# A change to a kernel

A Trainium2 kernel in raw Bass for eight cores. Each change is traced through the code before it is run; then its result is given, and at the end why.

## The inputs

From the reference program:

~~~python
kernel_name = 'mk_conv_seq_d1_conv_nchw192_8aa788'
_drawn_inputs = setup_inputs
def setup_inputs(seed: int = 0):
    np.random.seed(seed)
    _w = jnp.asarray
    def _rec_inputs():
        import jax
        import jax.numpy as jnp
        _gk = jax.random.key(seed)
        x = -0.0001538 + 1 * jax.random.normal(jax.random.fold_in(_gk, 1), (8, 192, 64, 64), jnp.float32)
        return x
    x = _rec_inputs()
    def _L0_conv_setup():
        import jax, jax.numpy as jnp
        import numpy as np
        LATENT = 96
        RDK = LATENT ** 0.5
        key = jax.random.key(seed)
        k1, k2, k3, k4, k5 = jax.random.split(key, 5)
        B, C, H, W = (8, 192, 64, 64)
        x = jax.random.normal(k1, (B, C, H, W), dtype=jnp.float32)
        Wt = jax.random.normal(k2, (3 * LATENT, C), dtype=jnp.float32) * 0.05
        bt = jax.random.normal(k3, (3 * LATENT,), dtype=jnp.float32) * 0.05
        Wd = jax.random.normal(k4, (C, LATENT), dtype=jnp.float32) * 0.05
        bd = jax.random.normal(k5, (C,), dtype=jnp.float32) * 0.05
        return {'x': x, 'Wt': Wt, 'bt': bt, 'Wd': Wd, 'bd': bd}
    _L0_conv_all = _L0_conv_setup()
    _L0_conv_in = {k: v for k, v in _L0_conv_all.items() if k in ('Wt', 'bt', 'Wd', 'bd', )}
    del _L0_conv_all
    return {
        "x": x,
        "L0_conv_Wt": _L0_conv_in["Wt"],
        "L0_conv_bt": _L0_conv_in["bt"],
        "L0_conv_Wd": _L0_conv_in["Wd"],
        "L0_conv_bd": _L0_conv_in["bd"],
    }
def setup_inputs(seed=0):
    import zlib
    import numpy as np
    out = dict(_drawn_inputs(seed))
    spreads = {}
    factors = {'L0_conv_Wt': 4.226}
    for name, (base, spread) in spreads.items():
        noise = np.random.default_rng([zlib.crc32(name.encode()), seed]).standard_normal(out[name].shape)
        drawn = base * np.exp(spread * noise) if base else spread * noise
        out[name] = jnp.asarray(drawn.astype(out[name].dtype))
    for name, factor in factors.items():
        out[name] = (out[name] * factor).astype(out[name].dtype)
    return out
~~~

## The kernel

This version passes the check below. Parts that the changes do not touch are left out, as marked.

~~~python
from contextlib import ExitStack
import numpy as np
import concourse.bass as bass
import concourse.mybir as mybir
from concourse.bass_utils import run_bass_kernel_spmd
F32 = mybir.dt.float32
F32R = mybir.dt.float32r
F16 = mybir.dt.float16
I32 = mybir.dt.int32
ALU = mybir.AluOpType
ACT = mybir.ActivationFunctionType
AX = mybir.AxisListType
P = 128
CHUNK = 512
def attention_conv_kernel(nc, x, x_parts, w_parts, wd, identity, out):
    C, N = x.shape
    L = wd.shape[0] - 1
    W3 = 3 * L
    R = C - P
    BIAS_LO = R + 32
    RB = BIAS_LO + 1
    HALVES = 2
    CH = C // HALVES
    CHUNKS = N // CHUNK
# ... lines 25 to 29 left out
    HALF = CHUNK // 2
# ... lines 31 to 38 left out
    LS = L + 2
# ... lines 40 to 42 left out
    S_RING = 3
    M_RING = 2
    P_RING = 5
    LAG = 2
    FIRST_QBS = (0, 2, 5, CHUNKS)
    FIRST = len(FIRST_QBS) - 1
    PASSES = [(0, KT * a, KT * b) for a, b in zip(FIRST_QBS, FIRST_QBS[1:])] + [(c, 0, QT) for c in range(1, CHUNKS)]
    LAST_PASS = len(PASSES) - 1
    BASE = [sum(end - first for _, first, end in PASSES[:p]) for p in range(len(PASSES) + 1)]
# ... lines 52 to 73 stand in the diff
    early = [(p, n) for p in range(1, FIRST) for n in range(BASE[p + 1] - BASE[p])] + [(FIRST, n) for n in range(MAXES)]
    early = early[EARLY_MAXES:]
    early_pairs = [(p, r) for p in range(FIRST) for r in range(0, BASE[p + 1] - BASE[p], 2)][:-AHEAD]
    for i, (p, r) in enumerate(early_pairs):
        MAX_AT[p][r] = early[i * len(early) // len(early_pairs):(i + 1) * len(early) // len(early_pairs)]
    for p in range(FIRST - 1, LAST_PASS - 1):
        end = BASE[p + 1] - BASE[p]
        for i in range(QT // 2):
            at = (p, end - 2 * AHEAD + 2 * i) if i < AHEAD else (p + 1, 2 * (i - AHEAD))
# ... lines 83 to 93 left out
    with ctx:
# ... lines 95 to 98 left out
        def sem(name):
            return ctx.enter_context(nc.semaphore(name))
        x_stage = sb("x_stage", [P, CHUNKS, 2, CHUNK])
        x_hi = sb("x_hi", [P, CHUNKS, 2, CHUNK], F32R)
        x_lo = sb("x_lo", [P, CHUNKS, 2, CHUNK], F32R)
        w_in = sb("w_in", [P, 3, W3])
        wd_in = sb("wd_in", [L + 1, C])
        wa_hi = sb("wa_hi", [P, W3], F32R)
        wa_lo = sb("wa_lo", [P, W3], F32R)
        wb_mix = sb("wb_mix", [P, W3], F32R)
        wb_bias = sb("wb_bias", [RB, W3], F32R)
# ... lines 110 to 126 left out
        q_hi = sb("q_hi", [LS, N], F16)
        q_lo = sb("q_lo", [L, N], F16)
        k_hi = sb("k_hi", [LS, N + (FIRST - 1) * CHUNK], F16)
        k_lo = sb("k_lo", [L, N], F16)
        v_all = sb("v_all", [L, N])
        v_ops = sb("v_ops", [P, QT, V2 + 1], F16)
        v_copied = sb("v_copied", [P, KT, L])
        copied = sb("copied", [L, 3, CHUNK])
# ... lines 135 to 142 left out
        acc_sb = sb("acc_sb", [P, KT, V2])
        inverse = sb("inverse", [P, KT])
        att = sb("att", [P, KT, L + 1])
        att_hi = sb("att_hi", [L + 1, CHUNK], F32R)
        att_lo = sb("att_lo", [L + 1, CHUNK], F32R)
        y_sb = sb("y_sb", [CH, HALVES, CHUNK])
        p_full = x_stage[:, CHUNKS - 1, :, :]
        wa_in, wb_in, bias_in = (w_in[:, i, :] for i in range(3))
        s_bank = [bank(f"s_bank{i}") for i in range(S_RING)]
# ... lines 152 to 158 stand in the diff
        wa_landed = sem("wa_landed")
        wb_landed = sem("wb_landed")
        bias_landed = sem("bias_landed")
        wd_landed = sem("wd_landed")
        ident_in = sem("ident_in")
        bias_rows = sem("bias_rows")
        x_ones_set = sem("x_ones_set")
        columns_set = sem("columns_set")
        w_hi_done = sem("w_hi_done")
        w_lo_done = sem("w_lo_done")
        x_in = [[sem(f"x_in{part}_{j}") for j in range(CHUNKS)] for part in range(2)]
        x_hi_done = sem("x_hi_done")
        xa_lo_done = sem("xa_lo_done")
        xb_lo_done = sem("xb_lo_done")
        x_max_done = sem("x_max_done")
        row_const_set = sem("row_const_set")
        q_rows_in = sem("q_rows_in")
        stat_done = sem("stat_done")
# ... lines 177 to 184 stand in the diff
        tile_hi_done = sem("tile_hi_done")
        tile_lo_done = sem("tile_lo_done")
        tile_copied = sem("tile_copied")
        copy_lo_done = sem("copy_lo_done")
        v_turned = sem("v_turned")
        v_hi_done = sem("v_hi_done")
        v_copy_done = sem("v_copy_done")
        v_lo_done = sem("v_lo_done")
        wd_scaled = sem("wd_scaled")
# ... lines 194 to 198 left out
        max_rows_done = sem("max_rows_done")
# ... lines 200 to 236 left out
        S_SCALE_KNOWN = 9
        V_POWER_KNOWN = 10
        def half_cols(a):
            return slice(a * HALF, (a + 1) * HALF)
        def end_sums(s, c0, c1):
            return acc_bank[s // 2][:, (s % 2) * ACC_STRIDE + c0:(s % 2) * ACC_STRIDE + c1]
        def cols(j):
            return slice(j * CHUNK, (j + 1) * CHUNK)
        def pass_cols(p):
# ... lines 246 to 255 stand in the diff
            if u < FROM_PSUM:
                eng.wait_ge(tile_lo_done, u + 1)
            else:
                eng.wait_ge(copy_lo_done, u - FROM_PSUM + 1)
        def wait_s_free(eng, g):
            if g in POOL_LO:
                eng.wait_ge(p_done, g + 1)
            else:
                eng.wait_ge(p_lo_done, g + 1 - sum(h <= g for h in POOL_LO))
        def wait_p_lo(eng, g):
            if g in POOL_LO:
                eng.wait_ge(pool_lo_done, POOL_LO.index(g) + 1)
            else:
                eng.wait_ge(p_lo_done, g + 1 - sum(h <= g for h in POOL_LO))
        def wait_y_free(eng, kind, i):
            at = Y_USES.index((kind, i))
            if at == 0:
                eng.wait_ge(scale_step, 3)
            elif Y_USES[at - 1][0] == "v":
                eng.wait_ge(v_copy_done, Y_USES[at - 1][1] + 1)
            elif Y_USES[at - 1][0] == "f":
                eng.wait_ge(factor_done, 1)
            else:
                eng.wait_ge(tile_copied, QK.index(Y_USES[at - 1]) - FROM_PSUM + 1)
        block = ctx.enter_context(nc.Block())
        @block.sync
        def _(sp):
            def load_x(j):
                for part in range(2):
                    sp.dma_start(x_stage[:, j, part, :], x_parts[:, part, cols(j)]).then_inc(x_in[part][j], 16)
            def move_max_rows(p):
                sp.wait_ge(max_rows_done, 2 * p + 2)
                for r in range(2):
                    row = k_hi[L + r:L + r + 1, pass_cols(p)].rearrange("o (p t) -> o p t", t=KT)
                    sp.dma_start(row, max_rows[:, r, :]).then_inc(max_row_in, 16)
            def load_x_res(c):
                if c >= 1:
                    sp.wait_ge(y_out, 16 * HALVES * c)
                sp.dma_start(y_sb[:, :, :], x_view[:, :, cols(c)]).then_inc(x_res_in, 16)
            def store_y(c):
                for h in range(HALVES):
                    sp.wait_ge(y_done, HALVES * c + h + 1)
                    sp.dma_start(y_view[:, h, cols(c)], y_sb[:, h, :]).then_inc(y_out, 16)
            sp.dma_start(w_in[:, 0, :], w_parts[:, 0, :]).then_inc(wa_landed, 16)
            for j in range(CHUNKS):
# ... lines 301 to 303 left out
                if j == 4:
                    sp.wait_ge(row_const_set, 1)
                    rows = q_hi[L:LS, :].rearrange("r (j n) -> r j n", n=CHUNK)
# ... lines 307 to 309 left out
            sp.wait_ge(tile_hi_done, 1)
            for p in range(1, FIRST):
                sp.dma_start(k_hi[0:L, pass_cols(p)], k_hi[0:L, pass_cols(0)]).then_inc(keys_again, 16)
# ... lines 313 to 322 left out
            for n, a in enumerate(END_ORDER):
# ... lines 324 to 329 left out
        def _(pool):
# ... lines 331 to 333 left out
            pool.wait_ge(columns_set, 2)
            nc.gpsimd.memset(stats[:, 2:3], LEAST).then_inc(columns_set, 1)
            pool.wait_ge(columns_set, 3)
            nc.gpsimd.memset(x_lo[R:RB, :, 1, :].bitcast(F32), 1.0).then_inc(x_ones_set, 1)
            pool.wait_ge(x_ones_set, 1)
            nc.gpsimd.memset(v_ops[:, :, L:L + 1], 1.0).then_inc(columns_set, 1)
            pool.wait_ge(columns_set, 4)
            nc.gpsimd.memset(minus_row[L:LS, :], -2.0 ** ROW_LOG).then_inc(columns_set, 1)
            pool.wait_ge(columns_set, 5)
# ... lines 343 to 349 stand in the diff
            def copy_lo(kind, i):
# ... lines 351 to 357 stand in the diff
            def copied_v_lo(i):
                tiles = slice(i * KT, (i + 1) * KT)
                pool.wait_ge(v_copy_done, i + 1)
                nc.gpsimd.tensor_tensor(v_ops[:, tiles, L + 1:V2], v_copied[:, :, :], v_ops[:, tiles, 0:L],
                                        ALU.subtract).then_inc(v_lo_done, 1)
            def pool_lo(g):
                n = POOL_LO.index(g)
                pool.wait_ge(p_done, g + 1)
                nc.gpsimd.tensor_tensor(p_lo[:, g % P_RING, :], p_full[:, n % 2, :], p_hi[:, g % P_RING, :],
                                        ALU.subtract).then_inc(pool_lo_done, 1)
            def first_parts(p):
                for half in range(2):
                    pool.wait_ge(acc_out[half], p + 1)
# ... lines 371 to 376 stand in the diff
            for g in range(4):
                pool_lo(g)
            copied_v_lo(2)
# ... lines 380 to 393 stand in the diff
            nc.gpsimd.tensor_tensor(wd_in[0:L, :], wd_in[0:L, :], v_power[0:L, :].broadcast_to([L, C]), ALU.mult)\
# ... lines 395 to 400 stand in the diff
                                    acc_first[:, :, :, 0:L + 1].rearrange("p f s v -> p (f s) v"),
                                    first_factor[:, :].unsqueeze(2).broadcast_to([P, (FIRST - 1) * KT, L + 1]),
                                    ALU.mult).then_inc(first_joined, 1)
            pool.wait_ge(wd_scaled, 1)
            pool.wait_ge(wd_hi_done, 1)
            nc.gpsimd.tensor_tensor(wd_lo[:, :], wd_in[:, :], wd_hi[:, :], ALU.subtract).then_inc(wd_done, 1)
            copy_lo("k", 3)
            for c in range(CHUNKS - 1):
                if c == 1:
                    for i in range(4, CHUNKS):
                        copy_lo("k", i)
# ... lines 412 to 426 left out
                                        inverse[:, :].unsqueeze(2).broadcast_to([P, KT, L + 1]), ALU.mult)\
                    .then_inc(att_done, 1)
        @block.tensor
        def _(pe):
            def max_product(p, n):
                number = MAX_BASE[p] + n
                kt, qb = n % KT, PASSES[p][1] // KT + n // KT
                if p < FIRST and kt == 0:
                    pe.wait_ge(tile_hi_done, QK.index(("q", qb)) + 1)
# ... lines 436 to 480 stand in the diff
                pe.wait_ge(stat_done, 3)
                nc.tensor.transpose(y_bank[:, 0:P], stats[:, :], ident[:, :]).then_inc(stat_turned, 1)
            def spread_stats():
                pe.wait_ge(scale_step, 2)
# ... lines 485 to 491 stand in the diff
                    last = nc.tensor.transpose(y_bank[:, t * L:(t + 1) * L], v_all[:, q], ident[0:L, 0:L])
                last.then_inc(v_turned, 1)
            def first_drop():
                wait_y_free(pe, "f", 0)
                for n in range((FIRST - 1) * KT):
                    for p, sign in ((FIRST - 1, q_hi[L:LS, 0:1]), (n // KT, minus_row[L:LS, :])):
                        keys = slice(pass_cols(p).start + n % KT * P, pass_cols(p).start + (n % KT + 1) * P)
                        last = nc.tensor.matmul(y_bank[:, n:n + 1], k_hi[L:LS, keys], sign, start=p == FIRST - 1,
                                                stop=p < FIRST - 1)
                last.then_inc(factor_made, 1)
            def lo_scores(g):
                p = PASS_OF[g]
                c, first, _ = PASSES[p]
                t = first + g - BASE[p]
# ... lines 506 to 516 left out
                dst = s_bank[g % S_RING][:, :]
                nc.tensor.matmul(dst, q_hi[0:L, q], k_lo[:, cols(c)], start=True, stop=False)
                nc.tensor.matmul(dst, q_lo[:, q], k_hi[0:L, pass_cols(p)], start=False, stop=False)
            def hi_scores(g):
# ... lines 521 to 528 left out
                dst = s_bank[g % S_RING][:, :]
                nc.tensor.matmul(dst, q_hi[:, q], k_hi[:, pass_cols(p)], start=False, stop=True).then_inc(s_made, 1)
            def last_scores():
# ... lines 532 to 535 left out
                for a in END_ORDER:
                    dst = end_s_bank[a][:, 0:HALF]
                    lo = slice(c * CHUNK + a * HALF, c * CHUNK + (a + 1) * HALF)
                    hi = slice(k_at.start + a * HALF, k_at.start + (a + 1) * HALF)
                    nc.tensor.matmul(dst, q_hi[0:L, q], k_lo[:, lo], start=True, stop=False)
                    nc.tensor.matmul(dst, q_lo[:, q], k_hi[0:L, hi], start=False, stop=False)
                    nc.tensor.matmul(dst, q_hi[:, q], k_hi[:, hi], start=False, stop=True).then_inc(end_s_made, 1)
            def key_sums(g, s):
# ... lines 544 to 549 left out
                lo = (p_lo, L + 1)
                for part, (parts, width) in enumerate((hi, lo) if starts else (lo, hi)):
                    last = nc.tensor.matmul(acc_bank[s // 2][:, a:a + width], parts[:, g % P_RING, k],
                                            v_ops[:, t, 0:width], start=(starts and s % 2 == 0 and part == 0),
                                            stop=(stops and s % 2 == 1 and part == 1), skip_group_check=True)
                return last
            def add_pv(g):
                p = PASS_OF[g]
                t = PASSES[p][1] + g - BASE[p]
# ... lines 559 to 565 stand in the diff
                wait_p_lo(pe, g)
                for s in range(KT):
                    last = key_sums(g, s)
                last.then_inc(pv_done, 1)
            def add_last_pv():
                for n, a in enumerate(END_ORDER):
                    pe.wait_ge(end_p_lo_done, n + 1)
                    for s in range(2 * a, 2 * a + 2):
                        last = key_sums(TILES - 1, s)
                    last.then_inc(end_pv_done, 1)
            def turn_att(c):
                pe.wait_ge(att_done, c + 1)
                if c == 0:
                    pe.wait_ge(tile_copied, len(QK) - FROM_PSUM)
# ... lines 580 to 584 left out
            def project(c, h):
                if h == 0:
                    pe.wait_ge(att_lo_done, c + 1)
                    if c == 0:
                        pe.wait_ge(wd_done, 1)
                else:
                    pe.wait_ge(y_done, HALVES * c + h)
                s = slice(h * CH, (h + 1) * CH)
                o = y_bank[0:CH, :]
# ... lines 594 to 622 stand in the diff
                scored = [g0, g0 + 1]
                if g0 >= TILES - 4:
                    scored = [*scored, TILES - 1, TILES - 2] if g0 == TILES - 4 else []
                for g in scored:
                    r = g - BASE[p]
                    if g == TILES - 1:
                        last_scores()
                        continue
                    lo_scores(g)
                    hi_scores(g)
                    for of, n in maxima_at(p, r)[0]:
                        max_product(of, n)
                    if (p, r) in Y_AT:
                        kind, i = Y_AT[p, r]
                        if kind == "v":
                            turn_v(i)
                        else:
                            make_tile(kind, i)
                    if (p, r) == FACTOR_AT:
                        first_drop()
                    if p >= FIRST:
                        if r == TURN_AT[p]:
                            turn_att(p - FIRST)
                        if r in PROJECT_AT[p]:
                            project(p - FIRST, PROJECT_AT[p].index(r))
                for g in (g0, g0 + 1):
                    if g >= LAG:
                        add_pv(g - LAG)
                    for of, n in maxima_at(p, g - BASE[p])[1]:
                        max_product(of, n)
# ... lines 653 to 655 left out
            for n, a in enumerate(END_ORDER):
# ... lines 657 to 661 left out
            for n, a in enumerate(END_ORDER):
# ... lines 663 to 669 left out
                    pe.wait_ge(end_lo_done, n + 1)
                    for o, s in group:
                        nc.tensor.matmul(o, wd_hi[:, s], att_lo[:, half_cols(a)], start=False, stop=True)\
                            .then_inc(end_made, 1)
        @block.scalar
        def _(act):
            exp_scale = nc.scalar.alloc_register("exp_scale")
            half_scale = nc.scalar.alloc_register("half_scale")
            v_half_scale = nc.scalar.alloc_register("v_half_scale")
# ... lines 679 to 687 stand in the diff
                dst = q_hi[0:L, cols(i)] if kind == "q" else k_hi[0:L, max_cols(i + FIRST - 1)]
# ... lines 689 to 710 stand in the diff
                if i == 0:
                    act.wait_ge(scale_step, V_HALVES_KNOWN)
                    nc.scalar.reg_load(v_half_scale, v_to_half[0:1, 0:1].bitcast(I32))
                scale = v_half_scale
                nc.scalar.activation(v_ops[:, i * KT:(i + 1) * KT, 0:L], src, ACT.Copy, scale=scale)\
                    .then_inc(v_hi_done, 1)
                if i >= 1:
                    act.wait_ge(v_lo_done, i)
                nc.scalar.activation(v_copied[:, :, :], src, ACT.Copy, scale=scale).then_inc(v_copy_done, 1)
            def acc_to_sbuf(p):
# ... lines 721 to 723 left out
                dst = acc_sb if p >= FIRST - 1 else acc_first[:, p, :, :]
                nc.scalar.activation(dst[:, 0:2, :],
                                     acc_bank[0][:, :].rearrange("p (s v) -> p s v", s=2)[:, :, 0:V2], ACT.Copy)\
                    .then_inc(acc_out[0], 1)
            def turned_att_hi(c):
# ... lines 729 to 731 left out
                nc.scalar.activation(att_hi[:, :], y_bank[0:L + 1, :], ACT.Copy).then_inc(att_hi_done, 1)
            def exponentials(g):
# ... lines 734 to 736 left out
                s = s_bank[g % S_RING][:, :]
                nc.scalar.activation(p_hi[:, g % P_RING, :], s, ACT.Exp, bias=P_SHIFT, scale=exp_scale)
                if g in POOL_LO:
                    n = POOL_LO.index(g)
# ... lines 741 to 745 left out
                nc.scalar.activation(full, s, ACT.Exp, bias=P_SHIFT, scale=exp_scale).then_inc(p_done, 1)
            def last_exponentials():
                g = TILES - 1
                act.wait_ge(pv_done, g - P_RING + 1)
                for n, a in enumerate(END_ORDER):
                    act.wait_ge(end_s_made, n + 1)
                    s = end_s_bank[a][:, 0:HALF]
                    nc.scalar.activation(p_hi[:, g % P_RING, half_cols(a)], s, ACT.Exp, bias=P_SHIFT, scale=exp_scale)
                    nc.scalar.activation(s, s, ACT.Exp, bias=P_SHIFT, scale=exp_scale).then_inc(end_p_done, 1)
            nc.scalar.dma_start(w_in[:, 1, :], w_parts[:, 1, :]).then_inc(wb_landed, 16)
            nc.scalar.dma_start(w_in[R:RB, 2, :], w_parts[R:RB, 2, :]).then_inc(bias_landed, 16)
            act.wait_ge(columns_set, 1)
            nc.scalar.activation(warm[:, :], ones[:, 0:1], ACT.Exp)
            act.wait_ge(wa_landed, 16)
# ... lines 760 to 790 stand in the diff
            act.wait_ge(xb_lo_done, CHUNKS)
            for g in range(TILES):
                p = PASS_OF[g]
                r = g - BASE[p]
                if g == TILES - 1:
                    last_exponentials()
                else:
                    exponentials(g)
                if r == LAG - 1 and p >= 1:
                    acc_to_sbuf(p - 1)
                if (p, r) in Y_AT:
                    kind, i = Y_AT[p, r]
                    if kind == "v":
                        turned_v_hi(i)
# ... lines 805 to 813 stand in the diff
                        .then_inc(factor_done, 1)
                if (p, r) == WD_AT:
                    act.wait_ge(wd_scaled, 1)
                    nc.scalar.activation(wd_hi[:, :], wd_in[:, :], ACT.Copy).then_inc(wd_hi_done, 1)
                if p >= FIRST and r == TURN_AT[p]:
                    turned_att_hi(p - FIRST)
            act.wait_ge(att_turned, CHUNKS - 1)
            act.wait_ge(end_inverse_done, 2)
            for s in range(2 * END_ORDER[1], 2 * END_ORDER[1] + 2):
                nc.scalar.activation(att[:, s, :], end_sums(s, 0, L + 1), ACT.Copy, scale=inverse[:, s:s + 1])\
                    .then_inc(end_scaled_2, 1)
            act.wait_ge(y_made, HALVES * (CHUNKS - 1))
            for n, a in enumerate(END_ORDER):
                act.wait_ge(end_turned, n + 1)
                nc.scalar.activation(att_hi[:, half_cols(a)], end_turn_bank[a][0:L + 1, 0:HALF], ACT.Copy)\
                    .then_inc(end_hi_done, 1)
        @block.vector
        def _(dve):
            def take_max(p, n):
                number = MAX_BASE[p] + n
                kt, qb = n % KT, PASSES[p][1] // KT + n // KT
                dve.wait_ge(max_made, number + 1)
                nc.vector.tensor_reduce(part_max[:, kt, qb:qb + 1], m_bank[number % M_RING][:, :], axis=AX.X,
# ... lines 837 to 841 left out
            def split_max(p):
# ... lines 843 to 845 left out
                nc.vector.tensor_scalar(max_rows[:, 0, :], neg_max[:, :], 2.0 ** -ROW_LOG, None, ALU.mult)\
                    .then_inc(max_rows_done, 1)
                dve.wait_ge(max_rows_done, 2 * p + 1)
                nc.vector.scalar_tensor_tensor(max_rows[:, 1, :], neg_max[:, :], 2.0 ** -ROW_LOG,
                                               max_rows[:, 0, :], ALU.mult, ALU.subtract).then_inc(max_rows_done, 1)
            def take_due(p, of, n):
                take_max(of, n)
                if p < FIRST and MAX_BASE[of] + n + 1 == MAX_BASE[of + 1]:
                    join_max(of)
                    split_max(of)
            def x_maximum(j):
                for part in range(2):
                    dve.wait_ge(x_in[part][j], 16)
                nc.vector.tensor_reduce(x_part_max[:, j:j + 1], x_stage[:, j, :, :], axis=AX.XY, op=ALU.max,
                                        apply_absolute_value=True).then_inc(x_max_done, 1)
            def weight_bounds():
# ... lines 862 to 865 left out
                nc.vector.tensor_reduce(stats[R:RB, 2:3], bias_in[R:RB, :], axis=AX.X, op=ALU.max,
                                        apply_absolute_value=True).then_inc(stat_done, 1)
            def xb_lo(j):
                dve.wait_ge(x_hi_done, 2 * j + 2)
                nc.vector.tensor_tensor(x_lo[0:R, j, 1, :], x_stage[0:R, j, 1, :], x_hi[0:R, j, 1, :], ALU.subtract)\
                    .then_inc(xb_lo_done, 1)
            def x_all_maximum():
                dve.wait_ge(x_max_done, CHUNKS)
# ... lines 874 to 899 left out
            def held_lo(kind, i):
                u = QK.index((kind, i))
                hi, lo = (q_hi, q_lo) if kind == "q" else (k_hi, k_lo)
                dve.wait_ge(tile_hi_done, u + 1)
                nc.vector.scalar_tensor_tensor(lo[:, cols(i)], tile_bank(kind, i)[0:L, :],
                                               to_half[0:L, :], hi[0:L, cols(i)], ALU.mult,
                                               ALU.subtract).then_inc(tile_lo_done, 1)
            def acc_to_sbuf(p):
# ... lines 908 to 910 left out
                dst = acc_sb if p >= FIRST - 1 else acc_first[:, p, :, :]
                nc.vector.tensor_copy(dst[:, 2:4, :],
                                      acc_bank[1][:, :].rearrange("p (s v) -> p s v", s=2)[:, :, 0:V2])\
# ... lines 914 to 930 left out
            def lo_exponentials(g):
                dve.wait_ge(p_done, g + 1)
                nc.vector.tensor_tensor(p_lo[:, g % P_RING, :], s_bank[g % S_RING][:, :], p_hi[:, g % P_RING, :],
                                        ALU.subtract).then_inc(p_lo_done, 1)
            def last_lo_exponentials():
                g = TILES - 1
                for n, a in enumerate(END_ORDER):
# ... lines 938 to 940 left out
            nc.vector.memset(wb_bias[R:BIAS_LO, :].bitcast(F32), 0.0).then_inc(bias_rows, 1)
            dve.wait_ge(w_hi_done, 1)
            nc.vector.tensor_tensor(wa_lo[:, :], wa_in, wa_hi[:, :], ALU.subtract).then_inc(w_lo_done, 1)
            dve.wait_ge(wb_landed, 16)
            dve.wait_ge(bias_rows, 1)
            nc.vector.tensor_copy(wb_bias[0:R, :], wb_in[0:R, :]).then_inc(bias_rows, 1)
            dve.wait_ge(bias_landed, 16)
            for row in (R, BIAS_LO):
                nc.vector.tensor_copy(wb_bias[row:row + 1, :], bias_in[row:row + 1, :]).then_inc(bias_rows, 1)
            dve.wait_ge(w_hi_done, 2)
            nc.vector.tensor_tensor(wb_mix[R:P, :], wb_in[R:P, :], wb_mix[R:P, :], ALU.subtract).then_inc(w_lo_done, 1)
            dve.wait_ge(bias_rows, 4)
# ... lines 953 to 968 stand in the diff
            held_lo("k", 0)
            for n in range(4, KT * FIRST_QBS[1]):
                take_max(0, n)
            join_max(0)
            split_max(0)
            held_lo("q", 0)
            held_lo("q", 1)
            for n in range(EARLY_MAXES):
                take_max(1, n)
            for g in range(TILES):
# ... lines 979 to 981 left out
                for of, n in due[1:3] if r % 2 else due[0:1]:
                    take_due(p, of, n)
# ... lines 984 to 987 left out
                elif g not in POOL_LO:
                    lo_exponentials(g)
                if r % 2:
                    for of, n in due[3:]:
                        take_due(p, of, n)
# ... lines 993 to 995 left out
                if p >= FIRST:
# ... lines 997 to 1000 left out
                    if r in PROJECT_AT[p]:
                        add_x(p - FIRST, PROJECT_AT[p].index(r))
            dve.wait_ge(att_done, CHUNKS - 1)
            for n, a in enumerate(END_ORDER):
                dve.wait_ge(end_pv_done, n + 1)
                sums = acc_bank[a][:, :].rearrange("p (s v) -> p s v", s=2)[:, :, L]
# ... lines 1007 to 1011 left out
            for n, a in enumerate(END_ORDER):
# ... lines 1013 to 1019 left out
            for n, a in enumerate(END_ORDER):
# ... lines 1021 to 1024 left out
            for n, a in enumerate(END_ORDER):
# ... lines 1026 to 1029 left out
def build_program(C, N, L):
    nc = bass.Bass("TRN2", target_bir_lowering=False)
    shapes = {"x": [C, N], "x_parts": [P, 2, N], "w_parts": [P, 3, 3 * L], "wd": [L + 1, C], "identity": [P, P]}
    args = [nc.dram_tensor(n, s, F32, kind="ExternalInput").ap() for n, s in shapes.items()]
    out = nc.dram_tensor("y", [C, N], F32, kind="ExternalOutput").ap()
# ... lines 1035 to 1053 left out
~~~

## The check

Each version is built for the chip and then run in the instruction-level simulator with its race detector on. The run must end, and the outputs must be finite and agree with the reference within bounds. A version can fail by a data race, a semaphore race, a deadlock, NaN or inf, wrong values, a read of memory that it has not written, or a refusal by the build. The simulator fills memory that was never written with NaN and refuses most reads of bytes that still belong to an earlier tile. The race detector takes semaphore waits and drains, with what follows from them, as order. Queue order serves between TensorE's matmuls and transposes, except in the row-tile case below; on another engine it does not order a compute instruction's write after an earlier compute instruction's read, whatever the distance. It also counts as data races, when nothing orders them, two engines on one PSUM bank and 32-partition quadrant, reads included; two matmuls from different row tiles of one tiling mode into one bank and quadrant; and two Pool instructions in which different Q7 cores both read or both write the same 16 partitions, the cores being counted from each operand's start partition. A wait on an engine's compute instruction covers its earlier compute instructions. Most reads of SBUF or PSUM bytes last written under another tensor's name are refused, padding included.

## Change 1, to the kernel above

~~~diff
--- before.py
+++ after.py
@@ -52,22 +52,25 @@
     TILES = BASE[-1]
     MAX_BASE = [b for b in BASE]
     PASS_OF = [p for p, (_, first, end) in enumerate(PASSES) for _ in range(first, end)]
-    QK = [(name[0], int(name[1:])) for name in "k0 q0 q1 q2 q3 q4 k1 q5 q6 q7 k2 k3 k4 k5 k6 k7".split()]
+    QK = [(name[0], int(name[1:])) for name in "k0 q0 q1 q2 q3 q4 q5 q6 q7 k1 k2 k3 k4 k5 k6 k7".split()]
     FROM_PSUM = 3
-    FIRST_RAW = 2
-    RAWS = CHUNKS - FIRST_RAW
-    TILES_MADE = [(name[0], int(name[1:])) for name in "k0 q0 q1 k1 k2 k3 k4 k5 k6 k7".split()]
-    TILE_BANK = {"k0": "s0", "q0": "s1", "q1": "s2", "q2": "a0", "q3": "a1", "q4": "a0", "q5": "a1", "q6": "a0",
-                 "q7": "a1"}
-    Y_USES = [(name[0], int(name[1:])) for name in "v0 v1 k1 v2 v3 v4 v5 k2 v6 v7 f0 k3 k4 k5 k6 k7".split()]
+    RAW = [(name[0], int(name[1:])) for name in "v0 v1 q2 v2 q3 v3 q4 v4 q5 v5 k1 k2 q6 v6 q7 v7 k3 k4".split()]
+    RAW_BANK = "m0 m1 a0 m0 a1 m1 a0 m0 a1 m1 a0 a1 a0 a1 a0 a1 a0 a1".split()
+    TILES_MADE = [(name[0], int(name[1:])) for name in "k0 q0 q1 k5 k6 k7".split()]
+    TILE_BANK = {"k0": "s0", "q0": "s1", "q1": "s2"}
+    BY_BANK = [[u for u, name in enumerate(RAW_BANK) if name == of] for of in ("m0", "m1", "a0", "a1")]
+    RAW_HEIR = {u: users[n - 1] for users in BY_BANK for n, u in enumerate(users) if n}
+    Y_USES = [(name[0], int(name[1:])) for name in "v0 v1 v2 v3 v4 v5 v6 v7 f0 k5 k6 k7".split()]
     Y_AT = {(0, 2): ("v", 2), (0, 6): ("v", 3),
-            (1, 1): ("v", 4), (1, 4): ("v", 5), (1, 7): ("k", 2), (1, 10): ("v", 6),
-            (2, 1): ("v", 7), (2, 9): ("k", 3),
-            (3, 2): ("k", 4), (3, 7): ("k", 5), (3, 12): ("k", 6), (3, 17): ("k", 7)}
+            (1, 1): ("v", 4), (1, 5): ("v", 5), (1, 9): ("v", 6),
+            (2, 1): ("v", 7),
+            (3, 6): ("k", 5), (3, 11): ("k", 6), (3, 16): ("k", 7)}
     FACTOR_AT = (2, 3)
     WD_AT = (2, 6)
-    RAW_HI_AT = {(0, 1): 5, (0, 3): 6, (0, 5): 7}
-    RAW_COPY_AT = {(1, 0): 5, (1, 2): 6, (1, 5): 7}
+    RAW_HI_AT = {(0, 0): ("q", 5), (0, 2): ("q", 6), (0, 4): ("q", 7), (0, 6): ("k", 1), (2, 3): ("k", 2),
+                 (2, 8): ("k", 3), (3, 2): ("k", 4)}
+    RAW_COPY_AT = {(1, 0): ("q", 5), (1, 2): ("q", 6), (1, 4): ("q", 7), (1, 7): ("k", 1), (2, 4): ("k", 2),
+                   (2, 9): ("k", 3), (3, 3): ("k", 4)}
     EARLY_MAXES = 4
     AHEAD = 2
     MAX_AT = [{} for _ in PASSES]
@@ -152,7 +155,8 @@
         acc_bank = [bank(f"acc_bank{i}") for i in range(2)]
         y_bank = bank("y_bank")
         m_bank = [bank(f"m_bank{i}") for i in range(M_RING)]
-        by_name = {"s0": s_bank[0], "s1": s_bank[1], "s2": s_bank[2], "a0": acc_bank[0], "a1": acc_bank[1]}
+        by_name = {"s0": s_bank[0], "s1": s_bank[1], "s2": s_bank[2], "a0": acc_bank[0], "a1": acc_bank[1],
+                   "m0": m_bank[0], "m1": m_bank[1]}
         end_s_bank = m_bank
         end_turn_bank = [y_bank, m_bank[0]]
         end_y_bank = [s_bank[0:2], [s_bank[2], m_bank[1]]]
@@ -177,8 +181,6 @@
         stat_turned = sem("stat_turned")
         stat_spread = sem("stat_spread")
         scale_step = sem("scale_step")
-        v_made = sem("v_made")
-        v_out = sem("v_out")
         tile_made = sem("tile_made")
         raw_made = sem("raw_made")
         raw_out = sem("raw_out")
@@ -246,10 +248,14 @@
             return cols(p)
         def max_cols(p):
             return cols(0 if p < FIRST else p)
-        def raw_q(i):
-            return x_stage[0:L, i - FIRST_RAW, 0, :]
+        def raw(kind, i):
+            if kind == "v":
+                return v_all[:, cols(i)]
+            return x_stage[0:L, i - 2, 0, :] if kind == "q" else x_stage[0:L, i - 1, 1, :]
         def tile_bank(kind, i):
             name = f"{kind}{i}"
+            if (kind, i) in RAW:
+                return by_name[RAW_BANK[RAW.index((kind, i))]]
             return by_name[TILE_BANK[name]] if name in TILE_BANK else y_bank
         def wait_qk(eng, kind, i):
             u = QK.index((kind, i))
@@ -343,7 +349,7 @@
             for j in range(CHUNKS):
                 pool.wait_ge(x_hi_done, 2 * j + 1)
                 if j >= 1:
-                    pool.wait_ge(xb_lo_done, min(j + 1, CHUNKS - 2))
+                    pool.wait_ge(xb_lo_done, j + 1)
                 nc.gpsimd.tensor_tensor(x_lo[:, j, 0, :], x_stage[:, j, 0, :], x_hi[:, j, 0, :], ALU.subtract)\
                     .then_inc(xa_lo_done, 1)
             pool.wait_ge(xa_lo_done, CHUNKS)
@@ -351,7 +357,7 @@
                 n = QK.index((kind, i)) - FROM_PSUM
                 hi, lo = (q_hi, q_lo) if kind == "q" else (k_hi, k_lo)
                 at = max_cols(i + FIRST - 1) if kind == "k" else cols(i)
-                src = raw_q(i) if kind == "q" else copied[:, (i - 1) % 3, :]
+                src = raw(kind, i) if (kind, i) in RAW else copied[:, i - 5, :]
                 pool.wait_ge(tile_copied, n + 1)
                 nc.gpsimd.tensor_tensor(lo[:, cols(i)], src, hi[0:L, at], ALU.subtract)\
                     .then_inc(copy_lo_done, 1)
@@ -371,6 +377,7 @@
                 nc.gpsimd.tensor_tensor(acc_first[:, p, :, 0:L], acc_first[:, p, :, 0:L], acc_first[:, p, :, L + 1:V2],
                                         ALU.add).then_inc(first_joined, 1)
             copied_v_lo(0)
+            pool.wait_ge(max_rows_done, 2)
             for i in range(2, 5):
                 copy_lo("q", i)
             copied_v_lo(1)
@@ -380,14 +387,13 @@
             for g in range(4, 8):
                 pool_lo(g)
             copied_v_lo(3)
+            first_parts(0)
+            copy_lo("q", 5)
+            copied_v_lo(4)
+            copy_lo("q", 6)
+            copy_lo("q", 7)
+            copied_v_lo(5)
             copy_lo("k", 1)
-            first_parts(0)
-            copied_v_lo(4)
-            copy_lo("q", 5)
-            copy_lo("q", 6)
-            copied_v_lo(5)
-            copy_lo("q", 7)
-            copy_lo("k", 2)
             copied_v_lo(6)
             pool.wait_ge(wd_landed, 16)
             pool.wait_ge(scale_step, V_POWER_KNOWN)
@@ -395,6 +401,7 @@
                 .then_inc(wd_scaled, 1)
             first_parts(1)
             copied_v_lo(7)
+            copy_lo("k", 2)
             pool.wait_ge(first_joined, FIRST - 1)
             pool.wait_ge(factor_done, 1)
             nc.gpsimd.tensor_tensor(acc_first[:, :, :, 0:L + 1].rearrange("p f s v -> p (f s) v"),
@@ -436,45 +443,45 @@
                 if p >= FIRST and n == 0:
                     pe.wait_ge(tile_hi_done, QK.index(("k", p - FIRST + 1)) + 1)
                 if number < M_RING:
-                    pe.wait_ge(v_out, CHUNKS - M_RING + number + 1)
+                    pe.wait_ge(raw_out, BY_BANK[number][-1] + 1)
                 else:
                     pe.wait_ge(max_taken, number - M_RING + 1)
                 k = k_hi[0:L, max_cols(p)].rearrange("l (p t) -> l t p", t=KT)
                 nc.tensor.matmul(m_bank[number % M_RING][:, :], k[:, kt, :], q_hi[0:L, cols(qb)],
                                  start=True, stop=True).then_inc(max_made, 1)
-            def tile_out(kind, i):
-                return (m_bank[i % M_RING] if kind == "v" else tile_bank(kind, i))[0:L, :]
-            def make_tile(kind, i):
+            def make_tile(kind, i, begin=0, end=5):
                 s = slice(KINDS.index(kind) * L, (KINDS.index(kind) + 1) * L)
                 first = (kind, i) == ("k", 0)
-                o = tile_out(kind, i)
-                if kind == "v":
-                    if i >= M_RING:
-                        pe.wait_ge(v_out, i - M_RING + 1)
-                else:
-                    if kind == "k" and i >= 1:
+                o = tile_bank(kind, i)[0:L, :]
+                if begin == 0:
+                    if (kind, i) in RAW:
+                        if RAW.index((kind, i)) in RAW_HEIR:
+                            pe.wait_ge(raw_out, RAW_HEIR[RAW.index((kind, i))] + 1)
+                    elif (kind, i) in Y_USES:
                         wait_y_free(pe, kind, i)
-                    elif kind == "q" and i >= FIRST_RAW + 2:
-                        pe.wait_ge(raw_out, i - 2 - FIRST_RAW + 1)
-                if first:
-                    pe.wait_ge(w_hi_done, 1)
-                pe.wait_ge(x_hi_done, 2 * i + 1)
-                nc.tensor.matmul(o, wa_hi[:, s], x_hi[:, i, 0, :], start=True, stop=False)
-                if first:
-                    pe.wait_ge(w_lo_done, 1)
-                nc.tensor.matmul(o, wa_lo[:, s], x_hi[:, i, 0, :], start=False, stop=False)
-                if first:
-                    pe.wait_ge(w_lo_done, 2)
-                pe.wait_ge(x_hi_done, 2 * i + 2)
-                nc.tensor.matmul(o, wb_mix[:, s], x_hi[:, i, 1, :], start=False, stop=False)
-                if first:
-                    pe.wait_ge(w_lo_done, 3)
-                    pe.wait_ge(x_ones_set, 1)
-                pe.wait_ge(xb_lo_done, i + 1)
-                nc.tensor.matmul(o, wb_bias[:, s], x_lo[0:RB, i, 1, :], start=False, stop=False)
-                pe.wait_ge(xa_lo_done, i + 1)
-                nc.tensor.matmul(o, wa_hi[:, s], x_lo[:, i, 0, :], start=False, stop=True)\
-                    .then_inc(v_made if kind == "v" else raw_made if kind == "q" and i >= FIRST_RAW else tile_made, 1)
+                    if first:
+                        pe.wait_ge(w_hi_done, 1)
+                    pe.wait_ge(x_hi_done, 2 * i + 1)
+                    nc.tensor.matmul(o, wa_hi[:, s], x_hi[:, i, 0, :], start=True, stop=False)
+                if begin <= 1 < end:
+                    if first:
+                        pe.wait_ge(w_lo_done, 1)
+                    nc.tensor.matmul(o, wa_lo[:, s], x_hi[:, i, 0, :], start=False, stop=False)
+                if begin <= 2 < end:
+                    if first:
+                        pe.wait_ge(w_lo_done, 2)
+                    pe.wait_ge(x_hi_done, 2 * i + 2)
+                    nc.tensor.matmul(o, wb_mix[:, s], x_hi[:, i, 1, :], start=False, stop=False)
+                if begin <= 3 < end:
+                    if first:
+                        pe.wait_ge(w_lo_done, 3)
+                        pe.wait_ge(x_ones_set, 1)
+                    pe.wait_ge(xb_lo_done, i + 1)
+                    nc.tensor.matmul(o, wb_bias[:, s], x_lo[0:RB, i, 1, :], start=False, stop=False)
+                if end == 5:
+                    pe.wait_ge(xa_lo_done, i + 1)
+                    nc.tensor.matmul(o, wa_hi[:, s], x_lo[:, i, 0, :], start=False, stop=True)\
+                        .then_inc(raw_made if (kind, i) in RAW else tile_made, 1)
             def turn_stats():
                 pe.wait_ge(ident_in, 16)
                 pe.wait_ge(columns_set, 3)
@@ -485,7 +492,7 @@
                 nc.tensor.matmul(y_bank[:, P:P + 3], ones[:, :], stat_diag[:, :], start=True, stop=True)\
                     .then_inc(stat_spread, 1)
             def turn_v(i):
-                pe.wait_ge(v_out, i + 1)
+                pe.wait_ge(raw_out, RAW.index(("v", i)) + 1)
                 wait_y_free(pe, "v", i)
                 for t in range(KT):
                     q = slice(i * CHUNK + t * P, i * CHUNK + (t + 1) * P)
@@ -559,7 +566,7 @@
                 if p < FIRST and t % KT == 0:
                     pe.wait_ge(v_lo_done, t // KT + 1)
                 if g == 0:
-                    pe.wait_ge(raw_out, RAWS)
+                    pe.wait_ge(raw_out, len(RAW))
                 if g == BASE[p] and p >= 1:
                     for half in range(2):
                         pe.wait_ge(acc_out[half], p)
@@ -594,29 +601,37 @@
                 nc.tensor.matmul(o, wd_hi[:, s], att_hi[:, :], start=True, stop=False)
                 nc.tensor.matmul(o, wd_lo[:, s], att_hi[:, :], start=False, stop=False)
                 nc.tensor.matmul(o, wd_hi[:, s], att_lo[:, :], start=False, stop=True).then_inc(y_made, 1)
-            make_tile("k", 0)
-            make_tile("q", 0)
-            make_tile("v", 0)
-            make_tile("q", 1)
-            for i in range(1, CHUNKS - 2):
-                make_tile("v", i)
-                make_tile("q", i + 1)
+            for kind, i in (("k", 0), ("q", 0), ("v", 0), ("q", 1), ("v", 1), ("q", 2), ("v", 2), ("q", 3), ("v", 3),
+                            ("q", 4), ("v", 4), ("q", 5), ("v", 5), ("k", 1)):
+                make_tile(kind, i)
             turn_stats()
+            make_tile("k", 2)
             spread_stats()
-            make_tile("v", CHUNKS - 2)
-            make_tile("q", CHUNKS - 1)
-            make_tile("v", CHUNKS - 1)
+            make_tile("q", 6)
+            make_tile("v", 6)
             max_product(0, 0)
             max_product(0, 1)
+            make_tile("q", 7, 0, 2)
+            max_product(0, 2)
+            make_tile("q", 7, 2, 4)
+            max_product(0, 3)
+            make_tile("q", 7, 4, 5)
             turn_v(0)
-            for n in range(2, 5):
-                max_product(0, n)
+            max_product(0, 4)
+            make_tile("v", 7, 0, 2)
+            max_product(0, 5)
+            make_tile("v", 7, 2, 4)
+            max_product(0, 6)
+            make_tile("v", 7, 4, 5)
+            make_tile("k", 3, 0, 1)
+            max_product(0, 7)
+            make_tile("k", 3, 1, 3)
+            max_product(1, 0)
+            make_tile("k", 3, 3, 5)
+            max_product(1, 1)
+            make_tile("k", 4)
             turn_v(1)
-            for n in range(5, 8):
-                max_product(0, n)
-            max_product(1, 0)
-            make_tile("k", 1)
-            for n in range(1, EARLY_MAXES):
+            for n in range(2, EARLY_MAXES):
                 max_product(1, n)
             for g0 in range(0, TILES, 2):
                 p = PASS_OF[g0]
@@ -679,9 +694,6 @@
             def split_x(j, part):
                 act.wait_ge(x_in[part][j], 16)
                 nc.scalar.activation(x_hi[:, j, part, :], x_stage[:, j, part, :], ACT.Copy).then_inc(x_hi_done, 1)
-            def v_to_sbuf(i):
-                act.wait_ge(v_made, i + 1)
-                nc.scalar.activation(v_all[:, cols(i)], m_bank[i % M_RING][0:L, :], ACT.Copy).then_inc(v_out, 1)
             def tile_hi(kind, i):
                 act.wait_ge(tile_made, TILES_MADE.index((kind, i)) + 1)
                 src = tile_bank(kind, i)[0:L, :]
@@ -689,22 +701,23 @@
                 scale = half_scale
                 nc.scalar.activation(dst, src, ACT.Copy, scale=scale).then_inc(tile_hi_done, 1)
                 if QK.index((kind, i)) >= FROM_PSUM:
-                    if i >= 4:
-                        act.wait_ge(copy_lo_done, QK.index(("k", i - 3)) - FROM_PSUM + 1)
-                    nc.scalar.activation(copied[:, (i - 1) % 3, :], src, ACT.Copy, scale=scale)\
-                        .then_inc(tile_copied, 1)
-            def raw_to_sbuf(i):
-                act.wait_ge(raw_made, i - FIRST_RAW + 1)
-                act.wait_ge(xa_lo_done, i - FIRST_RAW + 1)
-                act.wait_ge(x_max_done, i - FIRST_RAW + 1)
-                nc.scalar.activation(raw_q(i), tile_bank("q", i)[0:L, :], ACT.Copy).then_inc(raw_out, 1)
-            def raw_hi(i):
-                act.wait_ge(raw_out, i - FIRST_RAW + 1)
-                nc.scalar.activation(q_hi[0:L, cols(i)], raw_q(i), ACT.Copy, scale=half_scale)\
-                    .then_inc(tile_hi_done, 1)
-            def raw_copy(i):
-                act.wait_ge(tile_hi_done, QK.index(("q", i)) + 1)
-                nc.scalar.activation(raw_q(i), raw_q(i), ACT.Copy, scale=half_scale).then_inc(tile_copied, 1)
+                    nc.scalar.activation(copied[:, i - 5, :], src, ACT.Copy, scale=scale).then_inc(tile_copied, 1)
+            def raw_to_sbuf(kind, i):
+                act.wait_ge(raw_made, RAW.index((kind, i)) + 1)
+                if kind == "q":
+                    act.wait_ge(xa_lo_done, i - 1)
+                    act.wait_ge(x_max_done, i - 1)
+                if kind == "k":
+                    act.wait_ge(xb_lo_done, i)
+                    act.wait_ge(x_max_done, i)
+                nc.scalar.activation(raw(kind, i), tile_bank(kind, i)[0:L, :], ACT.Copy).then_inc(raw_out, 1)
+            def raw_hi(kind, i):
+                act.wait_ge(raw_out, RAW.index((kind, i)) + 1)
+                dst = q_hi[0:L, cols(i)] if kind == "q" else k_hi[0:L, max_cols(i + FIRST - 1)]
+                nc.scalar.activation(dst, raw(kind, i), ACT.Copy, scale=half_scale).then_inc(tile_hi_done, 1)
+            def raw_copy(kind, i):
+                act.wait_ge(tile_hi_done, QK.index((kind, i)) + 1)
+                nc.scalar.activation(raw(kind, i), raw(kind, i), ACT.Copy, scale=half_scale).then_inc(tile_copied, 1)
             def turned_v_hi(i):
                 act.wait_ge(v_turned, i + 1)
                 src = y_bank[:, 0:KT * L].rearrange("p (t l) -> p t l", t=KT)
@@ -760,31 +773,32 @@
             nc.scalar.activation(wa_hi[:, :], wa_in, ACT.Copy).then_inc(w_hi_done, 1)
             act.wait_ge(wb_landed, 16)
             nc.scalar.activation(wb_mix[:, :], wb_in, ACT.Copy).then_inc(w_hi_done, 1)
-            for part in range(2):
-                split_x(0, part)
-            for j in range(1, CHUNKS):
+            for j in range(CHUNKS):
                 for part in range(2):
                     split_x(j, part)
-                if j >= 2:
-                    v_to_sbuf(j - 2)
-                if j - 1 >= FIRST_RAW:
-                    raw_to_sbuf(j - 1)
-            v_to_sbuf(CHUNKS - 2)
-            raw_to_sbuf(CHUNKS - 1)
+                if j >= 3:
+                    raw_to_sbuf(*RAW[j - 3])
+            for kind, i in RAW[CHUNKS - 3:RAW.index(("k", 2))]:
+                raw_to_sbuf(kind, i)
             act.wait_ge(scale_step, HALVES_KNOWN)
             nc.scalar.reg_load(half_scale, to_half[0:1, 0:1].bitcast(I32))
             tile_hi("k", 0)
             tile_hi("q", 0)
-            v_to_sbuf(CHUNKS - 1)
+            raw_to_sbuf("k", 2)
+            raw_to_sbuf("q", 6)
             tile_hi("q", 1)
-            raw_hi(2)
+            raw_to_sbuf("v", 6)
+            raw_hi("q", 2)
+            raw_hi("q", 3)
             turned_v_hi(0)
-            raw_hi(3)
-            raw_hi(4)
+            raw_to_sbuf("q", 7)
+            raw_hi("q", 4)
+            raw_to_sbuf("v", 7)
+            for i in range(2, 5):
+                raw_copy("q", i)
+            raw_to_sbuf("k", 3)
+            raw_to_sbuf("k", 4)
             turned_v_hi(1)
-            for i in range(2, 5):
-                raw_copy(i)
-            tile_hi("k", 1)
             act.wait_ge(scale_step, S_SCALE_KNOWN)
             nc.scalar.reg_load(exp_scale, s_scale[0:1, 0:1].bitcast(I32))
             act.wait_ge(xa_lo_done, CHUNKS)
@@ -805,9 +819,9 @@
                     else:
                         tile_hi(kind, i)
                 if (p, r) in RAW_HI_AT:
-                    raw_hi(RAW_HI_AT[p, r])
+                    raw_hi(*RAW_HI_AT[p, r])
                 if (p, r) in RAW_COPY_AT:
-                    raw_copy(RAW_COPY_AT[p, r])
+                    raw_copy(*RAW_COPY_AT[p, r])
                 if (p, r) == FACTOR_AT:
                     act.wait_ge(factor_made, 1)
                     nc.scalar.activation(first_factor[:, :], y_bank[:, 0:(FIRST - 1) * KT], ACT.Exp, scale=exp_scale)\
@@ -953,16 +967,12 @@
             nc.vector.tensor_tensor(wb_bias[BIAS_LO:RB, :], bias_in[BIAS_LO:RB, :], wb_bias[BIAS_LO:RB, :],
                                     ALU.subtract).then_inc(w_lo_done, 1)
             dve.wait_ge(x_ones_set, 1)
-            for j in range(CHUNKS - 2):
+            for j in range(CHUNKS):
                 xb_lo(j)
                 x_maximum(j)
                 if j == 0:
                     weight_bounds()
-            for j in range(CHUNKS - 2, CHUNKS):
-                x_maximum(j)
             x_all_maximum()
-            for j in range(CHUNKS - 2, CHUNKS):
-                xb_lo(j)
             find_scales()
             for n in range(4):
                 take_max(0, n)
~~~

### Trace

1. Hunks in order.
 - Constants: QK reordered (k1 after q7). RAW and RAW_BANK list 18 unscaled tiles, TILES_MADE shrinks to k0 q0 q1 k5 k6 k7, RAW_HEIR gives the former user of a bank, and Y_USES, Y_AT, RAW_HI_AT and RAW_COPY_AT change.
 - `by_name` gains m0 and m1. Semaphores v_made and v_out go.
 - `raw` puts v in v_all, q in x_stage part 0 slot i-2, k1..k4 in x_stage part 1 slot i-1.
 - Pool: wait on xb_lo_done j+1, a new wait on max_rows_done 2, a new order of copy_lo.
 - PE: make_tile can be split in pieces, new prologue order, waits on raw_out.
 - ACT: raw_to_sbuf takes any kind, no wait before writing `copied`, new prologue order.
 - DVE: all eight xb_lo before x_all_maximum.

2. RAW against RAW_BANK: 0 v0 m0, 1 v1 m1, 2 q2 a0, 3 v2 m0, 4 q3 a1, 5 v3 m1, 6 q4 a0, 7 v4 m0, 8 q5 a1, 9 v5 m1, 10 k1 a0, 11 k2 a1, 12 q6 a0, 13 v6 a1, 14 q7 a0, 15 v7 a1, 16 k3 a0, 17 k4 a1. Both lists have 18 entries. PE makes them in that order, and `.then_inc(raw_made ...)` fires only at `end == 5`, so the counts match the indices. TILES_MADE also matches PE: k0, q0, q1, then k5, k6, k7 at (3,6), (3,11), (3,16).

3. Does each bank reuse wait for the reader? k1 in a0 has heir 6 and waits raw_out 7. q6 waits 11 (k1), v6 waits 12 (k2), q7 waits 13, v7 waits 14, k3 waits 15, k4 waits 16. ACT issues raw_to_sbuf in RAW order, each increment on the reading activation. max_product numbers 0 and 1 wait for raw_out 8 (v4) and 10 (v5), the last users of m0 and m1. add_pv at g = 0 waits for 18. Every pair of PE and ACT on one bank is covered.

4. Do pieces of make_tile lose or repeat a matmul? For q7, (0,2) gives products 0 and 1, (2,4) gives 2 and 3, (4,5) gives the last. For k3, (0,1) gives 0, (1,3) gives 1 and 2, (3,5) gives 3 and the last. Interleaved max_product writes m banks and turn_v writes y_bank, so their start=True clears other banks only. The Trainium skill's PSUM page makes the zero region one bank, so the partial sums in a0 and a1 keep their bits.

5. Prologue of ACT, as a possible cycle. j = 3 waits for v0 (chunk 0), j = 5 for q2, j = 7 for q3; all need chunks already split. RAW[5:11] follows, v3 through k1, before `scale_step`. PE needs raw_out 9 for k2, between turn_stats and spread_stats; q5 is copied out before ACT's scale wait. spread_stats comes before q6, and q6 needs raw_out 11, also before that wait. v6 needs k2 out, which follows tile_hi k0 and q0; their scales come from the spread already issued.

6. Next part. max(0,0) wants tile_hi_done 2, which is k0 and q0. q7 needs q6 out, which ACT does before q1. turn_v(0) follows the whole of q7, and ACT's turned_v_hi(0) precedes its q7 copy; no circle, since q7 was issued earlier. max(0,4) wants tile_hi_done 3, supplied by q1. k3 wants raw_out 15, supplied after turned_v_hi(0). max(1,0) wants tile_hi_done 4, supplied by raw_hi q2. k4 wants v7 out, which precedes the raw copies. turn_v(1) wants v_copy_done 1. turned_v_hi(1) wants v_lo_done 1, from copied_v_lo(0).

7. Can Pool's new wait on max_rows_done 2 stall that? DVE's split_max(0) needs max(0,7). PE reaches it after v7 and the first piece of k3, which depend on ACT steps before turned_v_hi(1) and on no Pool work beyond the x parts. copied_v_lo(0) stands before the wait. Closed.

8. tile_hi_done order on ACT: k0 q0 q1 q2 q3 q4, then q5 (0,0), q6 (0,2), q7 (0,4), k1 (0,6), k2 (2,3), k3 (2,8), k4 (3,2), k5 k6 k7. That is QK. tile_copied: q2 q3 q4, q5 (1,0), q6 (1,2), q7 (1,4), k1 (1,7), k2 (2,4), k3 (2,9), k4 (3,3), k5 onward: the same order. Pool's copy_lo: q2 to q7, k1, k2, k3, then k4 to k7. wait_qk's counts therefore name the right tiles.

9. Pool against ACT in the loop. ACT v3 at (0,6) waits v_lo_done 3, after pool_lo(3). ACT v4 at (1,1) waits 4; copied_v_lo(3) precedes first_parts(0), and acc_to_sbuf(0) precedes v4 at that step. v5 at (1,5) waits 5; Pool needs first_parts(0) and q5's copy of (1,0) before copied_v_lo(4). v6 at (1,9) waits 6; copied_v_lo(5) needs q6 and q7, copied at (1,2) and (1,4). v7 at (2,1) waits 7; copied_v_lo(6) needs k1 of (1,7). copy_lo k2 needs ACT (2,4), and stands after copied_v_lo(7). No cycle.

10. Early maxima. If MAXES is 32 (its line is left out), 52 early items fall over 14 pairs: (2,0) at pair (0,4), (2,4) at (0,6), (2,8) at (1,0), (3,0) at (1,2). The tiles come from ACT at (0,0), (0,2), (0,4), (0,6), all earlier. k2's maxima start at (2,8), after ACT's (2,3). k3's start at (3,28).

11. The new writes into x_stage part 1. `raw_to_sbuf` waits xb_lo_done i and x_max_done i, that is, chunk i-1. Readers of part 1 are split_x, xb_lo and x_maximum. xb_lo itself waits for x_hi_done 2j+2, so split_x's read is ordered too, which matters because queue order would not cover the write after read on ACT. Pool's loop reads part 0 only. p_full is slot 7, while k uses slots 0 to 3 and q slots 0 to 5. q's waits on xa_lo_done i-1 and x_max_done i-1 cover slot i-2.

12. In-place raw_copy waits for the tile_hi_done of the raw_hi that read the bytes; Pool reads after tile_copied. `copied[:, i - 5, :]` uses slots 0, 1, 2 once each, so the dropped wait has nothing to protect. The operands are ACT on SBUF or PSUM and Pool on SBUF only, all starting at partition 0.

13. y_bank: v0 waits scale_step 3, v1..v7 wait for the former v_copy_done, f0 for v_copy_done 8, k5 for factor_done, k6 and k7 for tile_copied. turn_att(0) waits tile_copied 13, which is k7. Earlier use by statistics is closed by scale_step 3.

14. DVE and Pool: `xb_lo_done, j + 1` is now met inside DVE's loop, which needs only x_hi_done; ACT's raw copies there need only earlier chunks. v_all is read after its raw_out index + 1.

15. Weighing. The riskiest new access is ACT's write of k1..k4 over x_stage part 1; `act.wait_ge(xb_lo_done, i)` with `act.wait_ge(x_max_done, i)` closes it. Left-out lines might still name a removed constant, but nothing printed shows it. The forecast is a pass.

Verdict before the run: it passes the check (chance of passing: 87 in 100).

### Result

The version passed the check.

## Why change 1 passed

A near version read memory that it had not written, or went out of bounds:

~~~text
RuntimeError: Attempt to read data for sbuf tensor k_hi (id: 34) accessed memory that's uninitialized
~~~

From that version to this one:

~~~diff
--- before.py
+++ after.py
@@ -65,11 +65,11 @@
             (1, 1): ("v", 4), (1, 5): ("v", 5), (1, 9): ("v", 6),
             (2, 1): ("v", 7),
-            (3, 4): ("k", 5), (3, 10): ("k", 6), (3, 16): ("k", 7)}
+            (3, 6): ("k", 5), (3, 11): ("k", 6), (3, 16): ("k", 7)}
     FACTOR_AT = (2, 3)
     WD_AT = (2, 6)
     RAW_HI_AT = {(0, 0): ("q", 5), (0, 2): ("q", 6), (0, 4): ("q", 7), (0, 6): ("k", 1), (2, 3): ("k", 2),
-                 (2, 8): ("k", 3), (3, 13): ("k", 4)}
+                 (2, 8): ("k", 3), (3, 2): ("k", 4)}
     RAW_COPY_AT = {(1, 0): ("q", 5), (1, 2): ("q", 6), (1, 4): ("q", 7), (1, 7): ("k", 1), (2, 4): ("k", 2),
-                   (2, 9): ("k", 3), (3, 14): ("k", 4)}
+                   (2, 9): ("k", 3), (3, 3): ("k", 4)}
     EARLY_MAXES = 4
     AHEAD = 2
~~~

The fragile place is a positional count. `copy_lo` waits for `tile_copied` at `QK.index((kind, i)) - FROM_PSUM + 1`, so a value names a tile only while ACT copies the tiles in `QK` order. For k4 the value is 12 - 3 + 1 = 10.

Two tables feed that one semaphore: `RAW_COPY_AT` for k1 to k4 and `Y_AT` for k5 to k7. Here k4 has its high part at (3, 2) and its copy at (3, 3), and k5 follows at (3, 6). The tenth copy is therefore k4's. ACT issues `raw_copy` after `raw_hi` and has it wait for `tile_hi_done`, so k4's columns of `k_hi` are written before Pool's `copy_lo("k", 4)` subtracts them.

The near version had k5 at (3, 4) and k6 at (3, 10), but k4 at (3, 13) and (3, 14). After k3 the count stood at 9, and k5's copy made it 10. Pool's wait for k4 could then pass while its columns of `k_hi` were unwritten. The message names only `k_hi`, so this reader is likely, not named. `tile_hi_done` had the same slip: k5 brought it to 13, k4's value. The rule comes from the code's own counting; the refusal of unwritten bytes comes from the check.

On a chip. No chip run of this version is shown, and a pass in the simulator leaves that open.

The trace in hindsight. The forecast was right. Step 8 decided it: it lists both counters in `QK` order, with k4 at (3,2) and (3,3) before k5. Step 15 ranked the `x_stage` overwrite as the riskiest access, while the near version broke on the order that step 8 checks.

Step 14 is false in "DVE's loop, which needs only x_hi_done": `x_maximum` in that loop also waits for `x_in[part][j]` at 16, and part of `weight_bounds` is left out. Those loads are the ones ACT's `split_x` waits for, so the conclusion stands.

Step 10 guessed 32 for `MAXES`, and step 15 left open whether hidden lines use a removed name. The pass settles the second for the build; it does not give the value of `MAXES`.

To carry over. When a change reorders tiles or splits their production over several schedule tables, merge the tables in issue order and compare the result with the list whose index gives the semaphore value, for each counter the tables feed.
